# A change to a kernel

A Trainium2 kernel in raw Bass. Each change is traced through the code before it is run; then its result is given, and at the end why.

## The inputs

From the reference program:

~~~python
kernel_name = 'mk_conv_preact_d1_conv_nchw256_3b7cc1'
_drawn_inputs = setup_inputs
def setup_inputs(seed: int = 0):
    np.random.seed(seed)
    _w = jnp.asarray
    def _rec_inputs():
        import jax
        import jax.numpy as jnp
        _gk = jax.random.key(seed)
        x = -0.0003957 + 1 * jax.random.normal(jax.random.fold_in(_gk, 1), (16, 256, 56, 56), jnp.float32)
        return x
    x = _rec_inputs()
    def _L0_conv_setup():
        import jax, jax.numpy as jnp
        import numpy as np
        from jax import lax
        EPS = 0.0001
        K, STRIDE, PAD = (3, 1, 1)
        def _conv_nchw(x, w, stride, pad):
            return lax.conv_general_dilated(x, w, window_strides=(stride, stride), padding=[(pad, pad), (pad, pad)], dimension_numbers=('NCHW', 'OIHW', 'NCHW'))
        key = jax.random.key(seed)
        ks = jax.random.split(key, 6)
        N, C, H, W = (16, 256, 56, 56)
        Cout = 256
        return {'x': jax.random.normal(ks[0], (N, C, H, W), jnp.float32), 'bn_gamma': jax.random.uniform(ks[1], (C,), jnp.float32, 0.5, 1.5), 'bn_beta': jax.random.normal(ks[2], (C,), jnp.float32) * 0.1, 'conv_w': jax.random.normal(ks[3], (Cout, C, K, K), jnp.float32) * (1.0 / np.sqrt(C * K * K)), 'conv_b': jax.random.normal(ks[4], (Cout,), jnp.float32) * 0.01, 'beta_conv_b': jax.random.normal(ks[5], (1,), jnp.float32) * 0.01}
    _L0_conv_all = _L0_conv_setup()
    _L0_conv_in = {k: v for k, v in _L0_conv_all.items() if k in ('bn_gamma', 'bn_beta', 'conv_w', 'conv_b', 'beta_conv_b', )}
    del _L0_conv_all
    return {
        "x": x,
        "L0_conv_bn_gamma": _L0_conv_in["bn_gamma"],
        "L0_conv_bn_beta": _L0_conv_in["bn_beta"],
        "L0_conv_conv_w": _L0_conv_in["conv_w"],
        "L0_conv_conv_b": _L0_conv_in["conv_b"],
        "L0_conv_beta_conv_b": _L0_conv_in["beta_conv_b"],
    }
def setup_inputs(seed=0):
    import zlib
    import numpy as np
    out = dict(_drawn_inputs(seed))
    spreads = {}
    factors = {'L0_conv_conv_b': 8.0}
    for name, (base, spread) in spreads.items():
        noise = np.random.default_rng([zlib.crc32(name.encode()), seed]).standard_normal(out[name].shape)
        drawn = base * np.exp(spread * noise) if base else spread * noise
        out[name] = jnp.asarray(drawn.astype(out[name].dtype))
    for name, factor in factors.items():
        out[name] = (out[name] * factor).astype(out[name].dtype)
    return out
~~~

## The kernel

This version passes the check below. Parts that the changes do not touch are left out, as marked.

~~~python
from contextlib import ExitStack
import concourse.bass as bass
from concourse import mybir
F32 = mybir.dt.float32
F16 = mybir.dt.float16
U32 = mybir.dt.uint32
ALU = mybir.AluOpType
ACT = mybir.ActivationFunctionType
AX = mybir.AxisListType
P = 128
NI, C, H, W = 16, 256, 56, 56
CT = C // P
HR = H // 2
HPX = HR * W
XR = HR + 1
UR = HR + 3
Q = HR // 4
N = Q * W
K6 = 6
G4 = 2 * CT
GROUP = 8
GN_EPS, BN_EPS = 1e-5, 1e-4
VPLANE = {0: 0, 5: 1, 1: 2, 2: 3, 3: 4, 4: 5}
FIRST, SECOND, THIRD = (1, 3), (2, 4), (0, 5)
C_GROUP, C_COUNT = 0, P
C_FOLD = C_COUNT + W
C_WIDTH = C_FOLD + 32
SQ = 32
NB = HPX // SQ
TERMS = tuple((ci, digits, dx) for ci in range(CT) for dx in (1, 0, 2) for digits in range(2))
PIECES = 7
PIECE = H * W // PIECES
LAST_PARTS = ((0, N // 2), (N // 2, N))
def conv_preact(nc, x, w_t, gamma, beta, conv_b, beta_b, consts, sum_rows, map_rows, out):
    x_v = x.rearrange("n (c p) (h r) w -> n c h p (r w)", p=P, h=2)
    out_v = out.rearrange("n (c p) (h r) w -> n c h p (r w)", p=P, h=2)
    x_rows = x.rearrange("n (c p) h w -> n c p (h w)", p=P)
    row_windows = bass.AP(sum_rows.tensor, 0, [[(H + 2) * W, NI], [W, H], [1, 3 * W]])
    w_v = w_t.rearrange("(c p) t o -> p c (t o)", p=P)
    with ExitStack() as ctx:
        def sb(name, shape, dt=F32):
            return ctx.enter_context(nc.sbuf_tensor(name, shape, dt))
        def sem(name):
            return ctx.enter_context(nc.semaphore(name))
        xb = sb("xb", [P, CT, 2, XR * W])
        y = sb("y", [P, G4, HPX])
        U = sb("U", [P, CT, 2, K6, 3, C], F16)
        V = sb("V", [P, 2, CT, K6, 2, N], F16)
        u = sb("u", [P, 2, UR, W], F16)
        T = sb("T", [P, 66, W], F16)
        T8 = sb("T8", [P, HR, W], F16)
        D = sb("D", [P, 2, HR, W], F16)
        r = sb("r", [P, CT, HPX])
        ssum = sb("ssum", [P, HPX])
        quarter = sb("quarter", [P, 2, NB])
        bmap = sb("bmap", [P, 2, HPX])
        sn = sb("sn", [P, 2, 2, 2, N])
        ds = sb("ds", [P, 2, N])
        cs49 = sb("cs49", [NB, 2, SQ])
        crow = sb("crow", [H, 3, W + 2])
        vsum = sb("vsum", [H, W + 2])
        hsum = sb("hsum", [H, 2, W])
        bm = sb("bm", [H, W])
        rcount = sb("rcount", [H, W])
        cst = sb("cst", [P, C_WIDTH])
# ... lines 66 to 74 left out
        AB = sb("AB", [P, NI, 2, CT])
        eps = sb("eps", [P, 2])
        ab = sb("ab", [P, 2, 2, CT])
        spare = ssum[:, :]
        tmp = spare[:, 0:8 * NI * CT].rearrange("p (k s) -> p k s", k=8)
        bnv = spare[:, 8 * NI * CT:8 * (NI + 1) * CT].rearrange("p (k c) -> p k c", k=8)
        scratch = V[:, :, :, :, :, :].rearrange("p a c k h n -> p (a c k h n)").bitcast(F32)
# ... lines 82 to 85 left out
        acc = ctx.enter_context(nc.psum_tensor("acc", [P, 2, 2, 512], F32))
        csum = ctx.enter_context(nc.psum_tensor("csum", [P, 512], F32))
        box = ctx.enter_context(nc.psum_tensor("box", [P, 512], F32))
        w_in = [sem(f"w_in{c}") for c in range(CT)]
        vec_in, cst_in = sem("vec_in"), sem("cst_in")
        x_in = [sem(f"x_in{g}") for g in range(G4)]
# ... lines 92 to 98 left out
        step, dev_ready, grp = sem("step"), sem("dev_ready"), sem("grp")
        var_ready, root_out, coef_ready = (
            sem(s) for s in ("var_ready", "root_out", "coef_ready"))
        pads = sem("pads")
        ab_ready, u_ready, t_ready, t4_ready, t8_ready, cq_done, aq_done, v_ready = (
            sem(s) for s in ("ab_ready", "u_ready", "t_ready", "t4_ready", "t8_ready", "cq_done", "aq_done",
                             "v_ready"))
        quarter_ready = sem("quarter_ready")
        abs_done, q_ready, s_ready, cs_done, cs8_ready, cs_stored, crow_in = (
            sem(s) for s in ("abs_done", "q_ready", "s_ready", "cs_done", "cs8_ready",
                             "cs_stored", "crow_in"))
# ... lines 110 to 113 left out
        first_done, second_done, third_done, snap1, snap2 = (
            sem(s) for s in ("first_done", "second_done", "third_done", "snap1", "snap2"))
        ds_done, mid_done, y03_done, scaled, last_added = (
            sem(s) for s in ("ds_done", "mid_done", "y03_done", "scaled", "last_added"))
        WA = 13
        WP = 15
        def arrived(n):
            return 16 * n + 16
        def at_least(eng, s, value):
            if not (isinstance(value, int) and value <= 0):
                eng.wait_ge(s, value)
        def stat_image(k):
            pair, at = divmod(k, 4)
            return NI - 2 - 2 * pair + (at < 2), int(at < 2), at % 2
        def stat_buffer(a, c):
            if a:
                return y[:, 2 * c:2 * c + 2].rearrange("p g f -> p (g f)")
            return xb[:, c].rearrange("p h f -> p (h f)")[:, 0:H * W]
        def own_rows(g):
            first = W * (g // 2)
            return xb[:, g % 2, g // 2, first:first + HPX]
        def quads(t):
            return t.rearrange("p (q i w) -> p q i w", i=4, w=W)
        def by_row(t):
            return t.rearrange("p (q w) -> p q w", w=W)
        block = ctx.enter_context(nc.Block())
        @block.sync
        def _(sp):
# ... lines 142 to 146 left out
            def load_rows(src, g):
                h = g // 2
                first = (HR - 1) * W * h
                sp.dma_start(xb[:, g % 2, h], src[g % 2, :, first:first + XR * W]).then_inc(x_in[g], 16)
# ... lines 151 to 156 left out
            for c in range(CT):
                sp.wait_ge(stats_read, 2 * NI - 5 + c)
                for g in (c, 2 + c):
                    load_rows(x_rows[0], g)
            def crow_load(m):
                sp.wait_ge(cs8_ready, m + 1)
                sp.dma_start(sum_rows[m, W:W + H * W].rearrange("(h k f) -> k h f", h=2, f=SQ), cs49[:, :, :])\
                  .then_inc(cs_stored, 16)
                sp.wait_ge(cs_stored, 16 * m + 16)
                at_least(sp, vsum_ready, m)
                sp.dma_start(crow[:, :, 1:W + 1], row_windows[m].rearrange("r (k w) -> r k w", w=W))\
                  .then_inc(crow_in, 16)
            def load(n, src, g):
                if g == 3:
                    sp.wait_ge(u_ready, 4 * n + 8)
                if g < 3 or isinstance(n, int) and n == 0:
                    sp.wait_ge(abs_done, 4 * n + g + 5)
                load_rows(src, g)
            def first_load(g):
                sp.wait_ge(u_ready, g + 1)
                sp.wait_ge(abs_done, g + 1)
                load_rows(x_rows[1], g)
            def map_load(n, h):
                if h:
                    at_least(sp, scaled, 4 * n)
                sp.dma_start(bmap[:, h, :],
                             map_rows[n:n + 1, h * HPX:(h + 1) * HPX].to_broadcast([P, HPX]))\
                  .then_inc(bmap_in[h], 16)
            def map_store(n):
                sp.wait_ge(bm_ready, n + 1)
                sp.dma_start(map_rows[n].rearrange("(r w) -> r w", w=W), bm[:, :]).then_inc(bm_stored, 16)
                sp.wait_ge(bm_stored, 16 * n + 16)
            def image(n, ahead=None):
                crow_load(n)
                if ahead is not None:
                    load(n, ahead, 0)
                map_store(n)
                map_load(n, 0)
                if ahead is not None:
                    load(n, ahead, 1)
                map_load(n, 1)
                if ahead is not None:
                    load(n, ahead, 2)
                if ahead is not None:
                    load(n, ahead, 3)
            for g in range(G4):
                first_load(g)
            sp.wait_ge(zeros_in, 16)
            crow_load(0)
            map_store(0)
            map_load(0, 0)
            map_load(0, 1)
            for g in range(G4):
                load(0, x_rows[2], g)
            for n in range(1, NI - 2):
                image(n, x_rows[n + 2])
            image(NI - 2)
            image(NI - 1)
            for k, (lo, hi) in enumerate(LAST_PARTS):
                sp.wait_ge(last_added, k + 1)
                sp.dma_start(out_v[NI - 1, 1, 1][:, 4 * lo:4 * hi], y[:, 3, 4 * lo:4 * hi]).then_inc(last_out[k], 16)
            for g in range(G4):
                sp.wait_ge(y_out[g], 16 * (NI - (g == 3)))
            for k in range(2):
                sp.wait_ge(last_out[k], 16)
# ... lines 222 to 224 left out
            def after_own():
                pool.wait_ge(w_pool, done[0])
            def signal(ins):
                ins.then_inc(w_pool, 1)
                done[0] += 1
# ... lines 230 to 251 left out
            def store(s):
                n, g = divmod(s, G4)
                pool.wait_ge(x_added[g], 16 * n + 16)
                pool.dma_start(out_v[n, g % 2, g // 2], y[:, g]).then_inc(y_out[g], 16)
# ... lines 256 to 263 left out
        def _(act):
# ... lines 265 to 299 left out
            def coefficients(m, a):
                src = AB[:, m:m + 1] if isinstance(m, int) else AB[:, bass.ds(m, 1)]
                nc.scalar.activation(ab[:, a:a + 1], src, ACT.Copy).then_inc(ab_ready, 1)
                act.wait_ge(ab_ready, m + 1)
            def sign(m, a, g):
                s, c = 4 * m + g, g % 2
                act.wait_ge(x_in[g], arrived(m))
                at_least(act, t_ready, s - 1)
                nc.scalar.activation(u[:, g % 2, 1:1 + XR], by_row(xb[:, c, g // 2]),
                                     ACT.Sign, scale=ab[:, a, 0, c:c + 1], bias=ab[:, a, 1, c:c + 1])\
                  .then_inc(u_ready, 1)
            def planes(m, g):
                s, h = 4 * m + g, g // 2
                act.wait_ge(cq_done, s)
                act.wait_ge(aq_done, s)
                act.wait_ge(u_ready, s + 1)
                nc.scalar.activation(T[:, 30:60], u[:, g % 2, h:h + HR + 2], ACT.Relu, scale=2.0).then_inc(t_ready, 1)
                act.wait_ge(t_ready, s + 1)
                nc.scalar.activation(T8[:, :], T[:, 30:30 + HR], ACT.Copy, scale=4.0, bias=-3.0).then_inc(t8_ready, 1)
            def absolute(m, a, g):
                c, h = g % 2, g // 2
                act.wait_ge(x_in[g], arrived(m))
                if g < 3:
                    act.wait_ge(u_ready, 4 * m + g + 1)
                at_least(act, s_ready, 2 * m + h)
                nc.scalar.activation(r[:, c, 0:HPX], own_rows(g), ACT.Abs, scale=ab[:, a, 0, c:c + 1],
                                     bias=ab[:, a, 1, c:c + 1]).then_inc(abs_done, 1)
            def complement(m, h):
                act.wait_ge(abs_done, 4 * m + 2 * h + 2)
                nc.scalar.activation(r[:, 1, 0:HPX], r[:, 1, 0:HPX], ACT.Relu, scale=-1.0, bias=1.0)\
                  .then_inc(q_ready, 1)
            def channel_sums(m):
                act.wait_ge(cs_done, 2 * m + 2)
                at_least(act, cs_stored, 16 * m)
                nc.scalar.activation(cs49[:, :, :].rearrange("p h f -> p (h f)"), csum[0:NB, 0:2 * SQ],
                                     ACT.Copy, bias=float(P)).then_inc(cs8_ready, 1)
            def snapshot(n, g, half):
                s, b = 4 * n + g, g % 2
                act.wait_ge((first_done, second_done)[half], s + 1)
                at_least(act, mid_done, s - 1)
                nc.scalar.activation(sn[:, b, half], acc[:, b, :, 0:N], ACT.Copy, scale=inv_s[:, b:b + 1])\
                  .then_inc((snap1, snap2)[half], 1)
            act.wait_ge(coef_ready, 1)
            act.wait_ge(pads, 5)
            act.wait_ge(scale_ready, 2)
            coefficients(0, 0)
            sign(0, 0, 0)
            sign(0, 0, 1)
            sign(0, 0, 2)
            absolute(0, 0, 0)
# ... lines 350 to 352 left out
            snapshot(0, 0, 0)
            absolute(0, 0, 2)
            absolute(0, 0, 3)
            snapshot(0, 1, 0)
            snapshot(0, 0, 1)
            complement(0, 1)
            coefficients(1, 1)
            sign(1, 1, 0)
            planes(1, 0)
            sign(1, 1, 1)
            snapshot(0, 1, 1)
            channel_sums(0)
            planes(1, 1)
            snapshot(0, 2, 0)
            absolute(1, 1, 0)
            absolute(1, 1, 1)
            complement(1, 0)
            sign(1, 1, 2)
            snapshot(0, 2, 1)
            planes(1, 2)
            snapshot(0, 3, 0)
            sign(1, 1, 3)
            absolute(1, 1, 2)
            absolute(1, 1, 3)
            complement(1, 1)
            def image(n, a):
                for g in range(G4):
                    snapshot(n - 1, 3, 1) if g == 0 else snapshot(n, g - 1, 1)
                    planes(n, 3) if g == 0 else planes(n + 1, g - 1)
                    if g == 0:
                        channel_sums(n)
                        coefficients(n + 1, 1 - a)
                    snapshot(n, g, 0)
                    sign(n + 1, 1 - a, g)
                    for k in ((0,), (1,), (2, 3), ())[g]:
                        absolute(n + 1, 1 - a, k)
                        if k % 2:
                            complement(n + 1, k // 2)
            with act.Fori(0, (NI - 2) // 2) as i:
                image(2 * i + 1, 1)
                image(2 * i + 2, 0)
            for g in range(G4):
                snapshot(NI - 2, 3, 1) if g == 0 else snapshot(NI - 1, g - 1, 1)
                if g == 0:
                    planes(NI - 1, 3)
                    channel_sums(NI - 1)
                snapshot(NI - 1, g, 0)
            snapshot(NI - 1, 3, 1)
        @block.tensor
        def _(pe):
            pe.wait_ge(pads, 2)
            for c in range(CT):
                pe.wait_ge(w_abs, c + 1)
# ... lines 406 to 419 left out
            nc.tensor.matmul(acc[:, 0, 0, 0:NI * CT], grouped, mv[:, :, :, 1].rearrange("p n c -> p (n c)"),
                             start=True, stop=False).then_inc(grp, 1)
            pe.wait_ge(dev_ready, 1)
            nc.tensor.matmul(acc[:, 0, 0, 0:NI * CT], grouped, tmp[:, 1, :], start=False, stop=True)\
              .then_inc(grp, 1)
            def quarter_sums(m, h):
                pe.wait_ge(quarter_ready, 2 * m + h + 1)
                if h == 0:
                    at_least(pe, cs8_ready, m)
                nc.tensor.matmul(csum[0:NB, h * SQ:(h + 1) * SQ], quarter[:, h, :], cst[:, C_FOLD:C_FOLD + SQ],
                                 start=True, stop=True).then_inc(cs_done, 1)
            def products(n, a, g, planes, done, by_channels=False):
                h, co = g // 2, g % 2
                for part in range(CT if by_channels else 1):
                    if by_channels:
                        pe.wait_ge(v_ready, part + 1)
                    for bank, k in enumerate(planes):
                        for i, (ci, digits, dx) in enumerate(TERMS):
                            if by_channels and ci != part:
                                continue
                            lo, hi = max(0, 1 - dx), W - max(0, dx - 1)
                            last = nc.tensor.matmul(
                                by_row(acc[:, g % 2, bank, 0:N])[:, :, lo:hi],
                                U[:, ci, digits, k, dx, co * P:(co + 1) * P],
                                by_row(V[:, a, ci, VPLANE[k], h])[:, :, lo + dx - 1:hi + dx - 1],
                                start=(planes is FIRST and i == 0),
                                stop=(planes is THIRD and i == len(TERMS) - 1), skip_group_check=True)
                last.then_inc(done, 1)
            def first(n, a, g, by_channels=False):
                at_least(pe, y03_done, 4 * n + g - 1)
                products(n, a, g, FIRST, first_done, by_channels)
            def second(n, a, g):
                pe.wait_ge(snap1, 4 * n + g + 1)
                products(n, a, g, SECOND, second_done)
            def third(n, a, g):
                pe.wait_ge(snap2, 4 * n + g + 1)
                products(n, a, g, THIRD, third_done)
            def image(n, a):
                for g in range(G4):
                    if g % 2 == 0:
                        pe.wait_ge(v_ready, 4 * n + 2 + g)
                    first(n, a, g)
                    if g == 0:
                        quarter_sums(n, 0)
                        quarter_sums(n, 1)
                    third(n - 1, 1 - a, 3) if g == 0 else third(n, a, g - 1)
                    second(n, a, g)
            pe.wait_ge(coef_ready, 1)
            pe.wait_ge(root_out, 1)
            pe.wait_ge(var_ready, 1)
            pe.wait_ge(w_pool, WP * CT)
            first(0, 0, 0, by_channels=True)
            first(0, 0, 1)
            second(0, 0, 0)
            third(0, 0, 0)
            second(0, 0, 1)
            quarter_sums(0, 0)
            quarter_sums(0, 1)
            pe.wait_ge(v_ready, 4)
            first(0, 0, 2)
            third(0, 0, 1)
            second(0, 0, 2)
            first(0, 0, 3)
            third(0, 0, 2)
            second(0, 0, 3)
            with pe.Fori(0, (NI - 2) // 2) as i:
                image(2 * i + 1, 1)
                image(2 * i + 2, 0)
            image(NI - 1, 1)
            third(NI - 1, 1, 3)
        @block.vector
        def _(dve):
            steps = [0]
            def chain(ins):
                steps[0] += 1
                ins.then_inc(step, 1)
                dve.wait_ge(step, steps[0])
# ... lines 497 to 590 left out
            nc.vector.tensor_tensor(off, off, vec[:, 1, :], ALU.add)
            chain(nc.vector.tensor_tensor(of_ab(1), of_ab(0), by_c(mg), ALU.mult))
            nc.vector.tensor_tensor(of_ab(1), all_n(off), of_ab(1), ALU.subtract).then_inc(coef_ready, 1)
            def transform(m, a, g):
                c, h, s = g % 2, g // 2, 4 * m + g
                pair = lambda at: T[:, at:at + 62].rearrange("p (j r) w -> p j r w", j=2)[:, :, 0:28:4]
                rows = lambda t, at: t.rearrange("p (q i) w -> p i q w", i=4)[:, at:at + 2]
                both = lambda at: D[:, :, at:HR:4]
                vk = lambda first, step: V[:, a, c, first:first + step + 1:step, h].rearrange(
                    "p k (q w) -> p k q w", w=W)
                at_least(dve, v_ready, s)
                at_least(dve, cq_done, s)
                if isinstance(m, int) and m == 0:
                    dve.wait_ge(u_ready, s + 1)
                    nc.vector.tensor_scalar(T[:, 30:60], u[:, g % 2, h:h + HR + 2], 0.0, 2.0, ALU.max, ALU.mult)\
                      .then_inc(t_ready, 1)
                dve.wait_ge(t_ready, s + 1)
                nc.vector.tensor_scalar(T[:, 1:28:2], T[:, 31:58:2], 2.0, None, ALU.mult).then_inc(t4_ready, 1)
                if isinstance(m, int) and m == 0:
                    nc.vector.tensor_scalar(T8[:, :], T[:, 30:30 + HR], 4.0, 3.0, ALU.mult, ALU.subtract)\
                      .then_inc(t8_ready, 1)
                dve.wait_ge(t4_ready, s + 1)
                nc.vector.tensor_tensor(rows(D[:, 1], 1), pair(3), pair(1), ALU.subtract).then_inc(aq_done, 1)
                dve.wait_ge(t8_ready, s + 1)
                nc.vector.tensor_tensor(D[:, 0], T[:, 32:32 + HR], T8[:, :], ALU.subtract).then_inc(cq_done, 1)
                if not (isinstance(m, int) and m <= 1):
                    dve.wait_ge(third_done, 4 * m - 6 + 2 * h)
                dve.wait_ge(cq_done, s + 1)
                nc.vector.tensor_tensor(vk(0, 1), rows(D[:, 0], 2), rows(D[:, 0], 0), ALU.subtract)
                dve.wait_ge(aq_done, s + 1)
                nc.vector.tensor_tensor(vk(2, 2), both(2), both(1), ALU.add)
                nc.vector.tensor_tensor(vk(3, 2), both(2), both(1), ALU.subtract).then_inc(v_ready, 1)
            def pair_sum(m, h):
                dve.wait_ge(abs_done, 4 * m + 2 * h + 1)
                dve.wait_ge(q_ready, 2 * m + h + 1)
                at_least(dve, quarter_ready, 2 * m + h)
                nc.vector.scalar_tensor_tensor(out=ssum[:, :], in0=r[:, 0, 0:HPX], scalar=1.0, in1=r[:, 1, 0:HPX],
                                               op0=ALU.min, op1=ALU.subtract).then_inc(s_ready, 1)
            def fold(m, h):
                dve.wait_ge(s_ready, 2 * m + h + 1)
                at_least(dve, cs_done, 2 * m)
                nc.vector.tensor_reduce(quarter[:, h, :], ssum[:, :].rearrange("p (b i) -> p b i", i=SQ), AX.X,
                                        ALU.add, apply_transpose=True).then_inc(quarter_ready, 1)
            def beta_map(n):
                dve.wait_ge(crow_in, 16 * n + 16)
                nc.vector.tensor_reduce(vsum[:, :], crow[:, :, :].rearrange("r k w -> r w k"), AX.X, ALU.add)\
                  .then_inc(vsum_ready, 1)
                dve.wait_ge(vsum_ready, n + 1)
                nc.vector.tensor_tensor(hsum[:, 0, :], vsum[:, 0:W], vsum[:, 1:W + 1], ALU.add).then_inc(hpart, 1)
                dve.wait_ge(hpart, n + 1)
                nc.vector.tensor_tensor(hsum[:, 1, :], hsum[:, 0, :], vsum[:, 2:W + 2], ALU.add)\
                  .then_inc(hsum_ready, 1)
                dve.wait_ge(hsum_ready, n + 1)
                at_least(dve, bm_stored, 16 * n)
                nc.vector.scalar_tensor_tensor(out=bm[:, :], in0=hsum[:, 1, :], scalar=bb[0:H, :], in1=rcount[:, :],
                                               op0=ALU.add, op1=ALU.mult).then_inc(bm_ready, 1)
            def mid(n, g):
                s, b = 4 * n + g, g % 2
                dve.wait_ge(snap2, s + 1)
                at_least(dve, y03_done, s)
                nc.vector.scalar_tensor_tensor(out=ds[:, :, :], in0=sn[:, b, 0], scalar=2.0, in1=sn[:, b, 1],
                                               op0=ALU.mult, op1=ALU.subtract).then_inc(ds_done, 1)
                at_least(dve, y_out[g], 16 * n)
                dve.wait_ge(ds_done, s + 1)
                yq = quads(y[:, g])
                nc.vector.scalar_tensor_tensor(out=yq[:, :, 1], in0=by_row(sn[:, b, 1, 1]), scalar=2.0,
                                               in1=by_row(ds[:, 0]), op0=ALU.mult, op1=ALU.add)
                nc.vector.scalar_tensor_tensor(out=yq[:, :, 2], in0=by_row(ds[:, 1]), scalar=4.0,
                                               in1=by_row(sn[:, b, 1, 0]), op0=ALU.mult, op1=ALU.add)\
                  .then_inc(mid_done, 1)
            def ends(n, g):
                s, b = 4 * n + g, g % 2
                dve.wait_ge(third_done, s + 1)
                for k, scale in ((0, inv_s), (1, inv_8)):
                    ins = nc.vector.scalar_tensor_tensor(
                        out=quads(y[:, g])[:, :, 3 * k], in0=by_row(acc[:, b, k, 0:N]), scalar=scale[:, b:b + 1],
                        in1=by_row(ds[:, 1 - k]), op0=ALU.mult, op1=ALU.add)
                ins.then_inc(y03_done, 1)
            def finish(n, g, part=None):
                s, b, h = 4 * n + g, g % 2, g // 2
                lo, hi = (4 * at for at in part or (0, N))
                dve.wait_ge(mid_done, s + 1)
                dve.wait_ge(y03_done, s + 1)
                dve.wait_ge(bmap_in[h], 16 * n + 16)
                nc.vector.scalar_tensor_tensor(out=y[:, g, lo:hi], in0=y[:, g, lo:hi], scalar=vec[:, 2, b:b + 1],
                                               in1=bmap[:, h, lo:hi], op0=ALU.add, op1=ALU.mult).then_inc(scaled, 1)
# ... lines 677 to 680 left out
                  .then_inc(last_added, 1)
            dve.wait_ge(w_pool, WP * CT)
            dve.wait_ge(coef_ready, 1)
            transform(0, 0, 0)
            transform(0, 0, 1)
            transform(0, 0, 2)
            pair_sum(0, 0)
            fold(0, 0)
            transform(0, 0, 3)
            pair_sum(0, 1)
            mid(0, 0)
            ends(0, 0)
            fold(0, 1)
            mid(0, 1)
            transform(1, 1, 0)
            beta_map(0)
            ends(0, 1)
            pair_sum(1, 0)
            transform(1, 1, 1)
            mid(0, 2)
            fold(1, 0)
            transform(1, 1, 2)
            ends(0, 2)
            pair_sum(1, 1)
            fold(1, 1)
            finish(0, 0)
            def image(n, a, prep=True):
                before = lambda g, back: (n, g - back) if g >= back else (n - 1, 4 + g - back)
                for g in range(G4):
                    if prep:
                        finish(*before(g, 3))
                    else:
                        for late in ((3,), (3, 2), (2,), (2,))[g]:
                            finish(*before(g, late))
                    if prep and g == 3:
                        pair_sum(n + 1, 1)
                    if prep and g == 2:
                        fold(n + 1, 0)
                    if g == 0:
                        transform(n, a, 3)
                    elif prep:
                        transform(n + 1, 1 - a, g - 1)
                    mid(*before(g, 1))
                    ends(*before(g, 1))
                    if g == 0:
                        beta_map(n)
                    if prep and g == 1:
                        pair_sum(n + 1, 0)
                    if prep and g == 3:
                        fold(n + 1, 1)
            with dve.Fori(0, (NI - 2) // 2) as i:
                image(2 * i + 1, 1)
                image(2 * i + 2, 0)
            image(NI - 1, 1, prep=False)
            finish(NI - 1, 2)
            mid(NI - 1, 3)
            ends(NI - 1, 3)
            for k in range(2):
                finish(NI - 1, 3, LAST_PARTS[k])
                add_last(k)
def kernel(x, L0_conv_bn_gamma, L0_conv_bn_beta, L0_conv_conv_w, L0_conv_conv_b, L0_conv_beta_conv_b):
# ... lines 742 to 744 left out
    def column(v):
        return np.ascontiguousarray(np.asarray(v).reshape(CT, P).T)
# ... lines 747 to 751 left out
    rows = np.arange(H)
# ... lines 753 to 765 left out
    args = {name: nc.dram_tensor(name, v.shape, F32, kind="ExternalInput").ap() for name, v in arrays.items()}
    sum_rows = nc.dram_tensor("sum_rows", (NI, (H + 2) * W), F32, kind="Internal").ap()
    map_rows = nc.dram_tensor("map_rows", (NI, H * W), F32, kind="Internal").ap()
    out = nc.dram_tensor("out", (NI, C, H, W), F32, kind="ExternalOutput").ap()
# ... lines 770 to 774 left out
~~~

## The check

Each version is built for the chip and then run in the instruction-level simulator with its race detector on. The run must end, and the outputs must be finite and agree with the reference within bounds. A version can fail by a data race, a semaphore race, a deadlock, NaN or inf, wrong values, a read of memory that it has not written, or a refusal by the build. The simulator fills memory that was never written with NaN and refuses most reads of bytes that still belong to an earlier tile.

## Change 1, to the kernel above

~~~diff
--- before.py
+++ after.py
@@ -56,7 +56,7 @@
         bmap = sb("bmap", [P, 2, HPX])
         sn = sb("sn", [P, 2, 2, 2, N])
         ds = sb("ds", [P, 2, N])
-        cs49 = sb("cs49", [NB, 2, SQ])
+        cs98 = sb("cs98", [2 * NB, SQ])
         crow = sb("crow", [H, 3, W + 2])
         vsum = sb("vsum", [H, W + 2])
         hsum = sb("hsum", [H, 2, W])
@@ -75,6 +75,8 @@
         AB = sb("AB", [P, NI, 2, CT])
         eps = sb("eps", [P, 2])
         ab = sb("ab", [P, 2, 2, CT])
+        neg_b = sb("neg_b", [P, 1])
+        D00 = sn[:, 1].rearrange("p k b n -> p (k b n)").bitcast(F16).rearrange("p (j r w) -> p j r w", j=2, w=W)
         spare = ssum[:, :]
         tmp = spare[:, 0:8 * NI * CT].rearrange("p (k s) -> p k s", k=8)
         bnv = spare[:, 8 * NI * CT:8 * (NI + 1) * CT].rearrange("p (k c) -> p k c", k=8)
@@ -100,9 +102,10 @@
         var_ready, root_out, coef_ready = (
             sem(s) for s in ("var_ready", "root_out", "coef_ready"))
         pads = sem("pads")
-        ab_ready, u_ready, t_ready, t4_ready, t8_ready, cq_done, aq_done, v_ready = (
-            sem(s) for s in ("ab_ready", "u_ready", "t_ready", "t4_ready", "t8_ready", "cq_done", "aq_done",
+        ab_ready, u0_ready, u_ready, t_ready, t4_ready, t8_ready, cq_done, aq_done, v_ready = (
+            sem(s) for s in ("ab_ready", "u0_ready", "u_ready", "t_ready", "t4_ready", "t8_ready", "cq_done", "aq_done",
                              "v_ready"))
+        v_first = sem("v_first")
         quarter_ready = sem("quarter_ready")
         abs_done, q_ready, s_ready, cs_done, cs8_ready, cs_stored, crow_in = (
             sem(s) for s in ("abs_done", "q_ready", "s_ready", "cs_done", "cs8_ready",
@@ -160,20 +163,21 @@
                     load_rows(x_rows[0], g)
             def crow_load(m):
                 sp.wait_ge(cs8_ready, m + 1)
-                sp.dma_start(sum_rows[m, W:W + H * W].rearrange("(h k f) -> k h f", h=2, f=SQ), cs49[:, :, :])\
+                sp.dma_start(sum_rows[m, W:W + H * W].rearrange("(k f) -> k f", f=SQ), cs98[:, :])\
                   .then_inc(cs_stored, 16)
                 sp.wait_ge(cs_stored, 16 * m + 16)
                 at_least(sp, vsum_ready, m)
                 sp.dma_start(crow[:, :, 1:W + 1], row_windows[m].rearrange("r (k w) -> r k w", w=W))\
                   .then_inc(crow_in, 16)
             def load(n, src, g):
-                if g == 3:
-                    sp.wait_ge(u_ready, 4 * n + 8)
-                if g < 3 or isinstance(n, int) and n == 0:
-                    sp.wait_ge(abs_done, 4 * n + g + 5)
+                sp.wait_ge(u_ready, 4 * n + g + 4)
+                sp.wait_ge(abs_done, 4 * n + g + 5)
                 load_rows(src, g)
             def first_load(g):
-                sp.wait_ge(u_ready, g + 1)
+                if g:
+                    sp.wait_ge(u_ready, g)
+                else:
+                    sp.wait_ge(u0_ready, 1)
                 sp.wait_ge(abs_done, g + 1)
                 load_rows(x_rows[1], g)
             def map_load(n, h):
@@ -186,32 +190,35 @@
                 sp.wait_ge(bm_ready, n + 1)
                 sp.dma_start(map_rows[n].rearrange("(r w) -> r w", w=W), bm[:, :]).then_inc(bm_stored, 16)
                 sp.wait_ge(bm_stored, 16 * n + 16)
-            def image(n, ahead=None):
+            def image(n, ahead):
+                load(n, ahead, 0)
                 crow_load(n)
-                if ahead is not None:
-                    load(n, ahead, 0)
+                load(n, ahead, 1)
                 map_store(n)
                 map_load(n, 0)
-                if ahead is not None:
-                    load(n, ahead, 1)
                 map_load(n, 1)
-                if ahead is not None:
-                    load(n, ahead, 2)
-                if ahead is not None:
-                    load(n, ahead, 3)
+                load(n, ahead, 2)
+                load(n, ahead, 3)
+            def last_maps(n):
+                crow_load(n)
+                map_store(n)
+                map_load(n, 0)
+                map_load(n, 1)
             for g in range(G4):
                 first_load(g)
+            load(0, x_rows[2], 0)
+            load(0, x_rows[2], 1)
             sp.wait_ge(zeros_in, 16)
             crow_load(0)
             map_store(0)
             map_load(0, 0)
             map_load(0, 1)
-            for g in range(G4):
-                load(0, x_rows[2], g)
+            load(0, x_rows[2], 2)
+            load(0, x_rows[2], 3)
             for n in range(1, NI - 2):
                 image(n, x_rows[n + 2])
-            image(NI - 2)
-            image(NI - 1)
+            last_maps(NI - 2)
+            last_maps(NI - 1)
             for k, (lo, hi) in enumerate(LAST_PARTS):
                 sp.wait_ge(last_added, k + 1)
                 sp.dma_start(out_v[NI - 1, 1, 1][:, 4 * lo:4 * hi], y[:, 3, 4 * lo:4 * hi]).then_inc(last_out[k], 16)
@@ -308,19 +315,13 @@
                 nc.scalar.activation(u[:, g % 2, 1:1 + XR], by_row(xb[:, c, g // 2]),
                                      ACT.Sign, scale=ab[:, a, 0, c:c + 1], bias=ab[:, a, 1, c:c + 1])\
                   .then_inc(u_ready, 1)
-            def planes(m, g):
-                s, h = 4 * m + g, g // 2
-                act.wait_ge(cq_done, s)
-                act.wait_ge(aq_done, s)
-                act.wait_ge(u_ready, s + 1)
-                nc.scalar.activation(T[:, 30:60], u[:, g % 2, h:h + HR + 2], ACT.Relu, scale=2.0).then_inc(t_ready, 1)
-                act.wait_ge(t_ready, s + 1)
-                nc.scalar.activation(T8[:, :], T[:, 30:30 + HR], ACT.Copy, scale=4.0, bias=-3.0).then_inc(t8_ready, 1)
             def absolute(m, a, g):
                 c, h = g % 2, g // 2
                 act.wait_ge(x_in[g], arrived(m))
-                if g < 3:
-                    act.wait_ge(u_ready, 4 * m + g + 1)
+                if isinstance(m, int) and 4 * m + g == 0:
+                    act.wait_ge(u0_ready, 1)
+                elif g < 3:
+                    act.wait_ge(u_ready, 4 * m + g)
                 at_least(act, s_ready, 2 * m + h)
                 nc.scalar.activation(r[:, c, 0:HPX], own_rows(g), ACT.Abs, scale=ab[:, a, 0, c:c + 1],
                                      bias=ab[:, a, 1, c:c + 1]).then_inc(abs_done, 1)
@@ -329,21 +330,21 @@
                 nc.scalar.activation(r[:, 1, 0:HPX], r[:, 1, 0:HPX], ACT.Relu, scale=-1.0, bias=1.0)\
                   .then_inc(q_ready, 1)
             def channel_sums(m):
-                act.wait_ge(cs_done, 2 * m + 2)
+                act.wait_ge(cs_done, m + 1)
                 at_least(act, cs_stored, 16 * m)
-                nc.scalar.activation(cs49[:, :, :].rearrange("p h f -> p (h f)"), csum[0:NB, 0:2 * SQ],
-                                     ACT.Copy, bias=float(P)).then_inc(cs8_ready, 1)
+                nc.scalar.activation(cs98[:, :], csum[0:2 * NB, 0:SQ], ACT.Copy, bias=float(P)).then_inc(cs8_ready, 1)
             def snapshot(n, g, half):
                 s, b = 4 * n + g, g % 2
                 act.wait_ge((first_done, second_done)[half], s + 1)
                 at_least(act, mid_done, s - 1)
+                if isinstance(n, int) and s == 1:
+                    act.wait_ge(v_ready, 1)
                 nc.scalar.activation(sn[:, b, half], acc[:, b, :, 0:N], ACT.Copy, scale=inv_s[:, b:b + 1])\
                   .then_inc((snap1, snap2)[half], 1)
             act.wait_ge(coef_ready, 1)
             act.wait_ge(pads, 5)
             act.wait_ge(scale_ready, 2)
             coefficients(0, 0)
-            sign(0, 0, 0)
             sign(0, 0, 1)
             sign(0, 0, 2)
             absolute(0, 0, 0)
@@ -353,37 +354,34 @@
             snapshot(0, 0, 0)
             absolute(0, 0, 2)
             absolute(0, 0, 3)
+            complement(0, 1)
+            snapshot(0, 0, 1)
             snapshot(0, 1, 0)
-            snapshot(0, 0, 1)
-            complement(0, 1)
             coefficients(1, 1)
             sign(1, 1, 0)
-            planes(1, 0)
             sign(1, 1, 1)
             snapshot(0, 1, 1)
-            channel_sums(0)
-            planes(1, 1)
-            snapshot(0, 2, 0)
             absolute(1, 1, 0)
             absolute(1, 1, 1)
+            snapshot(0, 2, 0)
+            channel_sums(0)
             complement(1, 0)
             sign(1, 1, 2)
             snapshot(0, 2, 1)
-            planes(1, 2)
+            sign(1, 1, 3)
             snapshot(0, 3, 0)
-            sign(1, 1, 3)
             absolute(1, 1, 2)
             absolute(1, 1, 3)
             complement(1, 1)
             def image(n, a):
                 for g in range(G4):
                     snapshot(n - 1, 3, 1) if g == 0 else snapshot(n, g - 1, 1)
-                    planes(n, 3) if g == 0 else planes(n + 1, g - 1)
                     if g == 0:
+                        coefficients(n + 1, 1 - a)
+                    sign(n + 1, 1 - a, g)
+                    snapshot(n, g, 0)
+                    if g == 1:
                         channel_sums(n)
-                        coefficients(n + 1, 1 - a)
-                    snapshot(n, g, 0)
-                    sign(n + 1, 1 - a, g)
                     for k in ((0,), (1,), (2, 3), ())[g]:
                         absolute(n + 1, 1 - a, k)
                         if k % 2:
@@ -393,10 +391,9 @@
                 image(2 * i + 2, 0)
             for g in range(G4):
                 snapshot(NI - 2, 3, 1) if g == 0 else snapshot(NI - 1, g - 1, 1)
+                snapshot(NI - 1, g, 0)
                 if g == 0:
-                    planes(NI - 1, 3)
                     channel_sums(NI - 1)
-                snapshot(NI - 1, g, 0)
             snapshot(NI - 1, 3, 1)
         @block.tensor
         def _(pe):
@@ -422,18 +419,18 @@
             pe.wait_ge(dev_ready, 1)
             nc.tensor.matmul(acc[:, 0, 0, 0:NI * CT], grouped, tmp[:, 1, :], start=False, stop=True)\
               .then_inc(grp, 1)
-            def quarter_sums(m, h):
-                pe.wait_ge(quarter_ready, 2 * m + h + 1)
-                if h == 0:
-                    at_least(pe, cs8_ready, m)
-                nc.tensor.matmul(csum[0:NB, h * SQ:(h + 1) * SQ], quarter[:, h, :], cst[:, C_FOLD:C_FOLD + SQ],
-                                 start=True, stop=True).then_inc(cs_done, 1)
-            def products(n, a, g, planes, done, by_channels=False):
+            def quarter_sums(m):
+                pe.wait_ge(quarter_ready, 2 * m + 2)
+                at_least(pe, cs8_ready, m)
+                nc.tensor.matmul(csum[0:2 * NB, 0:SQ], quarter[:, :, :].rearrange("p h b -> p (h b)"),
+                                 cst[:, C_FOLD:C_FOLD + SQ], start=True, stop=True).then_inc(cs_done, 1)
+            def products(n, a, g, planes, done, by_channels=False, banks=(0, 1)):
                 h, co = g // 2, g % 2
                 for part in range(CT if by_channels else 1):
                     if by_channels:
-                        pe.wait_ge(v_ready, part + 1)
-                    for bank, k in enumerate(planes):
+                        pe.wait_ge(v_first, part + 1)
+                    for bank in banks:
+                        k = planes[bank]
                         for i, (ci, digits, dx) in enumerate(TERMS):
                             if by_channels and ci != part:
                                 continue
@@ -444,48 +441,53 @@
                                 by_row(V[:, a, ci, VPLANE[k], h])[:, :, lo + dx - 1:hi + dx - 1],
                                 start=(planes is FIRST and i == 0),
                                 stop=(planes is THIRD and i == len(TERMS) - 1), skip_group_check=True)
-                last.then_inc(done, 1)
-            def first(n, a, g, by_channels=False):
-                at_least(pe, y03_done, 4 * n + g - 1)
-                products(n, a, g, FIRST, first_done, by_channels)
+                if 1 in banks:
+                    last.then_inc(done, 1)
+            def first(n, a, g, by_channels=False, banks=(0, 1)):
+                if 0 in banks:
+                    at_least(pe, y03_done, 4 * n + g - 1)
+                products(n, a, g, FIRST, first_done, by_channels, banks)
             def second(n, a, g):
                 pe.wait_ge(snap1, 4 * n + g + 1)
                 products(n, a, g, SECOND, second_done)
-            def third(n, a, g):
+            def third(n, a, g, banks=(0, 1)):
                 pe.wait_ge(snap2, 4 * n + g + 1)
-                products(n, a, g, THIRD, third_done)
-            def image(n, a):
+                products(n, a, g, THIRD, third_done, banks=banks)
+            def image(n, a, sums_at, split_at=None):
                 for g in range(G4):
                     if g % 2 == 0:
                         pe.wait_ge(v_ready, 4 * n + 2 + g)
                     first(n, a, g)
-                    if g == 0:
-                        quarter_sums(n, 0)
-                        quarter_sums(n, 1)
-                    third(n - 1, 1 - a, 3) if g == 0 else third(n, a, g - 1)
+                    if g == sums_at:
+                        quarter_sums(n)
+                    banks = (0,) if g == split_at else (0, 1)
+                    third(n - 1, 1 - a, 3) if g == 0 else third(n, a, g - 1, banks)
                     second(n, a, g)
+                    if g == split_at:
+                        third(n, a, g - 1, (1,))
             pe.wait_ge(coef_ready, 1)
             pe.wait_ge(root_out, 1)
             pe.wait_ge(var_ready, 1)
             pe.wait_ge(w_pool, WP * CT)
             first(0, 0, 0, by_channels=True)
-            first(0, 0, 1)
+            first(0, 0, 1, banks=(0,))
+            pe.wait_ge(v_ready, 2)
             second(0, 0, 0)
+            first(0, 0, 1, banks=(1,))
             third(0, 0, 0)
             second(0, 0, 1)
-            quarter_sums(0, 0)
-            quarter_sums(0, 1)
             pe.wait_ge(v_ready, 4)
             first(0, 0, 2)
+            quarter_sums(0)
             third(0, 0, 1)
             second(0, 0, 2)
             first(0, 0, 3)
             third(0, 0, 2)
             second(0, 0, 3)
             with pe.Fori(0, (NI - 2) // 2) as i:
-                image(2 * i + 1, 1)
-                image(2 * i + 2, 0)
-            image(NI - 1, 1)
+                image(2 * i + 1, 1, 1)
+                image(2 * i + 2, 0, 1)
+            image(NI - 1, 1, 0, split_at=3)
             third(NI - 1, 1, 3)
         @block.vector
         def _(dve):
@@ -591,35 +593,48 @@
             nc.vector.tensor_tensor(off, off, vec[:, 1, :], ALU.add)
             chain(nc.vector.tensor_tensor(of_ab(1), of_ab(0), by_c(mg), ALU.mult))
             nc.vector.tensor_tensor(of_ab(1), all_n(off), of_ab(1), ALU.subtract).then_inc(coef_ready, 1)
-            def transform(m, a, g):
-                c, h, s = g % 2, g // 2, 4 * m + g
+            def rows(t, at):
+                return t.rearrange("p (q i) w -> p i q w", i=4)[:, at:at + 2]
+            def v_planes(a, g, first, step):
+                return V[:, a, g % 2, first:first + step + 1:step, g // 2].rearrange("p k (q w) -> p k q w", w=W)
+            def differences(m, g, d):
+                h, s = g // 2, 4 * m + g
                 pair = lambda at: T[:, at:at + 62].rearrange("p (j r) w -> p j r w", j=2)[:, :, 0:28:4]
-                rows = lambda t, at: t.rearrange("p (q i) w -> p i q w", i=4)[:, at:at + 2]
-                both = lambda at: D[:, :, at:HR:4]
-                vk = lambda first, step: V[:, a, c, first:first + step + 1:step, h].rearrange(
-                    "p k (q w) -> p k q w", w=W)
-                at_least(dve, v_ready, s)
                 at_least(dve, cq_done, s)
-                if isinstance(m, int) and m == 0:
-                    dve.wait_ge(u_ready, s + 1)
-                    nc.vector.tensor_scalar(T[:, 30:60], u[:, g % 2, h:h + HR + 2], 0.0, 2.0, ALU.max, ALU.mult)\
-                      .then_inc(t_ready, 1)
+                if isinstance(m, int) and s == 0:
+                    dve.wait_ge(u0_ready, 1)
+                else:
+                    dve.wait_ge(u_ready, s)
+                nc.vector.tensor_scalar(T[:, 30:60], u[:, g % 2, h:h + HR + 2], 0.0, 2.0, ALU.max, ALU.mult)\
+                  .then_inc(t_ready, 1)
                 dve.wait_ge(t_ready, s + 1)
                 nc.vector.tensor_scalar(T[:, 1:28:2], T[:, 31:58:2], 2.0, None, ALU.mult).then_inc(t4_ready, 1)
-                if isinstance(m, int) and m == 0:
-                    nc.vector.tensor_scalar(T8[:, :], T[:, 30:30 + HR], 4.0, 3.0, ALU.mult, ALU.subtract)\
-                      .then_inc(t8_ready, 1)
+                nc.vector.tensor_scalar(T8[:, :], T[:, 30:30 + HR], 4.0, 3.0, ALU.mult, ALU.subtract)\
+                  .then_inc(t8_ready, 1)
                 dve.wait_ge(t4_ready, s + 1)
-                nc.vector.tensor_tensor(rows(D[:, 1], 1), pair(3), pair(1), ALU.subtract).then_inc(aq_done, 1)
+                nc.vector.tensor_tensor(rows(d[:, 1], 1), pair(3), pair(1), ALU.subtract).then_inc(aq_done, 1)
                 dve.wait_ge(t8_ready, s + 1)
-                nc.vector.tensor_tensor(D[:, 0], T[:, 32:32 + HR], T8[:, :], ALU.subtract).then_inc(cq_done, 1)
+                nc.vector.tensor_tensor(d[:, 0], T[:, 32:32 + HR], T8[:, :], ALU.subtract).then_inc(cq_done, 1)
+            def first_planes(m, a, g, d):
+                dve.wait_ge(cq_done, 4 * m + g + 1)
+                dve.wait_ge(aq_done, 4 * m + g + 1)
+                return nc.vector.tensor_tensor(v_planes(a, g, 2, 2), d[:, :, 2:HR:4], d[:, :, 1:HR:4], ALU.add)
+            def other_planes(m, a, g, d):
+                nc.vector.tensor_tensor(v_planes(a, g, 3, 2), d[:, :, 2:HR:4], d[:, :, 1:HR:4], ALU.subtract)
+                nc.vector.tensor_tensor(v_planes(a, g, 0, 1), rows(d[:, 0], 2), rows(d[:, 0], 0), ALU.subtract)\
+                  .then_inc(v_ready, 1)
+            def transform(m, a, g):
+                at_least(dve, v_ready, 4 * m + g)
+                differences(m, g, D)
                 if not (isinstance(m, int) and m <= 1):
-                    dve.wait_ge(third_done, 4 * m - 6 + 2 * h)
-                dve.wait_ge(cq_done, s + 1)
-                nc.vector.tensor_tensor(vk(0, 1), rows(D[:, 0], 2), rows(D[:, 0], 0), ALU.subtract)
-                dve.wait_ge(aq_done, s + 1)
-                nc.vector.tensor_tensor(vk(2, 2), both(2), both(1), ALU.add)
-                nc.vector.tensor_tensor(vk(3, 2), both(2), both(1), ALU.subtract).then_inc(v_ready, 1)
+                    dve.wait_ge(third_done, 4 * m - 6 + 2 * (g // 2))
+                first_planes(m, a, g, D)
+                other_planes(m, a, g, D)
+            def sign_first():
+                dve.wait_ge(x_in[0], 16)
+                chain(nc.vector.tensor_scalar(neg_b[:, :], AB[:, 0, 1, 0:1], -1.0, None, ALU.mult))
+                nc.vector.tensor_scalar(u[:, 0, 1:1 + XR], by_row(xb[:, 0, 0]), AB[:, 0, 0, 0:1], neg_b[:, 0:1],
+                                        ALU.mult, ALU.is_gt).then_inc(u0_ready, 1)
             def pair_sum(m, h):
                 dve.wait_ge(abs_done, 4 * m + 2 * h + 1)
                 dve.wait_ge(q_ready, 2 * m + h + 1)
@@ -628,7 +643,7 @@
                                                op0=ALU.min, op1=ALU.subtract).then_inc(s_ready, 1)
             def fold(m, h):
                 dve.wait_ge(s_ready, 2 * m + h + 1)
-                at_least(dve, cs_done, 2 * m)
+                at_least(dve, cs_done, m)
                 nc.vector.tensor_reduce(quarter[:, h, :], ssum[:, :].rearrange("p (b i) -> p b i", i=SQ), AX.X,
                                         ALU.add, apply_transpose=True).then_inc(quarter_ready, 1)
             def beta_map(n):
@@ -681,58 +696,73 @@
                   .then_inc(last_added, 1)
             dve.wait_ge(w_pool, WP * CT)
             dve.wait_ge(coef_ready, 1)
-            transform(0, 0, 0)
-            transform(0, 0, 1)
-            transform(0, 0, 2)
+            sign_first()
+            differences(0, 0, D00)
+            first_planes(0, 0, 0, D00).then_inc(v_first, 1)
+            differences(0, 1, D)
+            first_planes(0, 0, 1, D).then_inc(v_first, 1)
+            other_planes(0, 0, 0, D00)
+            other_planes(0, 0, 1, D)
             pair_sum(0, 0)
             fold(0, 0)
+            transform(0, 0, 2)
+            mid(0, 0)
             transform(0, 0, 3)
+            ends(0, 0)
             pair_sum(0, 1)
-            mid(0, 0)
-            ends(0, 0)
             fold(0, 1)
             mid(0, 1)
             transform(1, 1, 0)
+            ends(0, 1)
             beta_map(0)
-            ends(0, 1)
-            pair_sum(1, 0)
             transform(1, 1, 1)
             mid(0, 2)
+            pair_sum(1, 0)
+            ends(0, 2)
+            finish(0, 0)
             fold(1, 0)
             transform(1, 1, 2)
-            ends(0, 2)
             pair_sum(1, 1)
-            fold(1, 1)
-            finish(0, 0)
-            def image(n, a, prep=True):
+            def image(n, a):
                 before = lambda g, back: (n, g - back) if g >= back else (n - 1, 4 + g - back)
                 for g in range(G4):
-                    if prep:
-                        finish(*before(g, 3))
-                    else:
-                        for late in ((3,), (3, 2), (2,), (2,))[g]:
-                            finish(*before(g, late))
-                    if prep and g == 3:
+                    finish(*before(g, 3))
+                    mid(*before(g, 1))
+                    if g == 2:
+                        fold(n + 1, 0)
+                    if g == 3:
                         pair_sum(n + 1, 1)
-                    if prep and g == 2:
-                        fold(n + 1, 0)
+                    ends(*before(g, 1))
                     if g == 0:
                         transform(n, a, 3)
-                    elif prep:
+                        fold(n, 1)
+                    else:
+                        if g == 1:
+                            beta_map(n)
                         transform(n + 1, 1 - a, g - 1)
-                    mid(*before(g, 1))
-                    ends(*before(g, 1))
-                    if g == 0:
-                        beta_map(n)
-                    if prep and g == 1:
+                    if g == 1:
                         pair_sum(n + 1, 0)
-                    if prep and g == 3:
-                        fold(n + 1, 1)
             with dve.Fori(0, (NI - 2) // 2) as i:
                 image(2 * i + 1, 1)
                 image(2 * i + 2, 0)
-            image(NI - 1, 1, prep=False)
-            finish(NI - 1, 2)
+            last = NI - 1
+            fold(last, 1)
+            finish(last - 1, 1)
+            mid(last - 1, 3)
+            ends(last - 1, 3)
+            transform(last, 1, 3)
+            beta_map(last)
+            finish(last - 1, 2)
+            mid(last, 0)
+            ends(last, 0)
+            finish(last - 1, 3)
+            mid(last, 1)
+            ends(last, 1)
+            finish(last, 0)
+            mid(last, 2)
+            finish(last, 1)
+            ends(last, 2)
+            finish(last, 2)
             mid(NI - 1, 3)
             ends(NI - 1, 3)
             for k in range(2):
~~~

### Trace

1. The hunks in order.
- `cs49` [49,2,32] becomes `cs98` [98,32]. `neg_b` [P,1] is added, and `D00` is an fp16 view of `sn[:, 1]`. Semaphores `u0_ready` and `v_first` are added.
- SP: `crow_load` layout, waits of `load`/`first_load`, order inside `image`, `last_maps`.
- ACT: `planes` and `sign(0,0,0)` removed; waits of `absolute`, `channel_sums` and `snapshot`; order.
- PE: one `quarter_sums` per image, `v_first`, bank splits in `products`, places in `image`.
- DVE: `transform` split into `differences`, `first_planes`, `other_planes`; `sign_first`; `fold` wait; prologue, loop and tail order.

2. `u_ready` counts. ACT no longer signs group 0, so sign s=4m+g leaves `u_ready` at s.
- `differences` waits `u_ready, s` (or `u0_ready` at s=0).
- `load(n, src, g)` overwrites group s=4(n+1)+g, waiting `u_ready, 4*n+g+4` and `abs_done, 4*n+g+5`: exactly that sign and that Abs.
- `first_load(0)` uses `u0_ready, 1`; `first_load(3)` uses 3 and `abs_done` 4.
All agree with the shifted count.

3. Is `u` overwritten early? `sign` waits `t_ready, s - 1`, which is the T read of s-2. `sign(0,0,2)` needs `t_ready` 1 from `differences(0,0)`, which also follows the DVE write of slot 0. `t_ready`, `t4_ready` and `t8_ready` now come from DVE alone, once per s. T and T8 reuse waits `cq_done, s`. The earlier aq read is waited by `aq_done` in `first_planes`.

4. `sign_first` legality and value. `AB[:, 0, 0, 0:1]` and `neg_b` are both fp32 [P,1], so they have the same dtype, as the Trainium skill's Vector engine page requires of two pointer scalars. `chain` orders `neg_b` before its use, and `x_in[0]` 16 orders xb. The result is 1 where A·x > -b; after `ALU.max` with 0 and times 2 this equals the old Sign path except on a rounding tie. Fp16 holds it exactly.

5. Pad row of `u`. `differences(0,0)` reads `u[:, 0, 0:30]`, and `sign_first` writes rows 1 to 29, so row 0 must come from a pad write. Formerly this was ordered through ACT's `act.wait_ge(pads, 5)`. DVE now has only `w_pool, WP * CT`, `coef_ready` and its own signals before that read. The pad writer is in left-out lines, so whether it precedes those on DVE or Pool cannot be settled here. For group 1 onward ACT's wait still leads. This is a residual risk, not a finding.

6. `D00` space and lifetime. `sn[:, 1]` has 2·2·392 = 1568 fp32 = 3136 fp16, and D needs 2·28·56 = 3136. The next write there is `snapshot(0,1,0)`, which waits `v_ready, 1`. That is raised by the last D00 reader, the second op of `other_planes(0,0,0,D00)`; the Trainium skill calls the Vector queue strict FIFO. `snapshot(0,0,*)` writes `sn[:, 0]`. Only rows 1 and 2 of each four of `d[:, 1]` are written, and `first_planes`/`other_planes` read only those. D is untouched between `differences(0,1,D)` and `other_planes(0,0,1,D)`; `transform(0,0,2)` then waits `v_ready` 2.

7. V planes. FIRST=(1,3) maps to VPLANE 2 and 4, which `first_planes` writes (2:5:2). SECOND maps to 3 and 5, and THIRD to 0 and 1, both in `other_planes`. PE's first products wait `v_first` 1, then 2. `first(0,0,1,banks=(0,))` needs both channels' planes 2 and 4, already covered. `v_ready` 2 precedes `second(0,0,0)`. Each bank's start falls at ci=0, i=0. `first_done` rises only when bank 1 is issued, after bank 0, and matmuls complete in order.

8. Channel sums. lhsT is `quarter` as [128,98], rhs [128,32], output `csum[0:98, 0:32]`, inside one bank and starting at partition 0. Row h·49+b gives the same DRAM order as the old `(h k f)`. `quarter_sums(m)` waits `quarter_ready` 2m+2 and `cs8_ready` m. `fold` waits `cs_done, m`, and ACT waits `cs_done, m + 1`. One increment per image matches all three.

9. Prologue deadlock check (ACT lines 350 to 352 are left out; later waits imply Abs 1, the first complement and sign 3 there).
- DVE runs group 0 without ACT, so ACT's sign 2 gets `t_ready` 1.
- `pair_sum(0,0)` precedes Abs 2's `s_ready` 1; then `snapshot(0,0,1)` feeds `mid(0,0)`.
- `transform(0,0,3)` gives `t_ready` 4 before `mid(0,1)`, so ACT passes `sign(1,1,1)` and reaches `snapshot(0,1,1)`.
- `beta_map(0)` needs `crow_in`: SP first does `load(0,..,1)`, with `u_ready` 5 and `abs_done` 6. ACT meets those before `channel_sums(0)`, whose `cs_done` 1 follows `fold(0,1)`. `snapshot(0,2,0)` ahead of it needs `first_done` 3 and `mid_done` 1, both available.
- `sign(1,1,3)` needs `t_ready` 6 from `transform(1,1,1)`. `finish(0,0)` follows `beta_map(0)`.
No cycle appears.

10. Loop, n=1. DVE g0: `ends(0,3)`, after `mid(0,3)`, uses PE's `third(0,..,3)`, with `v_ready` 6 already present; then `transform(1,1,3)` and `fold(1,1)` (`quarter_ready` 4).
- PE's `quarter_sums(1)` at g=1 therefore has its input before DVE waits `ends(1,0)`. Indeed DVE g1 `ends(1,0)` needs `third(1,0)`, behind that sum, and the fold is earlier on DVE.
- ACT g1: `sign(2,1)` needs `t_ready` 8 (group 7), then `channel_sums(1)`. SP's `load(1,..,0)` needs `u_ready` 8 and `abs_done` 9, and `crow_load(1)` follows, then `beta_map(1)`.
- ACT g2: `sign(2,2)` needs `t_ready` 9 from `transform(2,0,0)`, after `beta_map(1)`. DVE's `mid(1,1)` at g2 wants `snapshot(1,1,1)`, which ACT issues before that sign.
- `transform(2,0,0)` needs `third_done` 2. `mid(1,2)` needs ACT past Abs 2 and 3, whose `s_ready` 5 came at g1.
A middle n shifts every count by 4 (or 2, or 1), so it repeats.

11. `bmap` overwrite. `map_load(n,0)` has no `scaled` wait; it follows `bm_ready` n+1. `beta_map(n)` is now at g1, after `finish(n-1,1)` at g0. Half 1 waits `scaled` 4n, given by `finish(n-1,3)` at g2. SP then does `load(n,..,2)`, and nothing at DVE g0 to g2 needs that later load.

12. Tail. `fold(15,1)` waits `cs_done` 15 and comes first, so PE's `quarter_sums(15)` at `sums_at` 0 gets `quarter_ready` 32 before `third(14,..,3)`. `transform(15,1,3)` follows with `third_done` 56 and gives `v_ready` 64. `channel_sums(15)` stands after `snapshot(15,0,0)`, whose `mid_done` 59 is present. At `split_at=3`, third bank 0 of group 62, second of 63, then third bank 1 raises `third_done` 63. `second(15,..,3)` needs `snap1` 64, whose snapshot needs only `first_done` 64 and `mid_done` 62. `ends(15,2)` waits for the late increment without blocking that chain. `finish` runs in group order, so `scaled` keeps its order; `add_last` is left out.

13. Forecast. No cycle, stale count or wrong layout was found. The riskiest visible new access is `D00` over `sn[:, 1]`, closed by `act.wait_ge(v_ready, 1)`. The unseen pad writer of step 5 keeps a modest chance of a race. The version is expected to pass.

Verdict before the run: it passes the check (chance of passing: 85 in 100).

### Result

The version passed the check.

## Why change 1 passed

A near version deadlocked:

~~~text
DeadlockException: Deadlock detected!
simulate(): machine quiescent with 40 timeline(s) still parked — deadlock:
  core 0 I-1027: parked on SemWait { wait: SyncWait { sync_type: semaphore, id: 140, ant_name: Some("u_ready"), wait_mode: sem_ge_reg, wait_value: None, wait_reg: Some("Activation_tmp_1024") }, receive_overhead_ns: 4 }
  core 0 I-171: parked on SemWait { wait: SyncWait { sync_type: semaphore, id: 140, ant_name: Some("u_ready"), wait_mode: sem_ge_imm, wait_value: Some(11), wait_reg: None }, receive_overhead_ns: 0 }
[cut]
~~~

From that version to this one:

~~~diff
--- before.py
+++ after.py
@@ -321,5 +321,5 @@
                 if isinstance(m, int) and 4 * m + g == 0:
                     act.wait_ge(u0_ready, 1)
-                else:
+                elif g < 3:
                     act.wait_ge(u_ready, 4 * m + g)
                 at_least(act, s_ready, 2 * m + h)
~~~

The place most easily broken is the guard in `absolute`. The loop's ACT order is `((0,), (1,), (2, 3), ())[g]`: at g=2 it issues `absolute(n + 1, 1 - a, 3)`, and only at g=3 `sign(n + 1, 1 - a, 3)`, which alone brings `u_ready` to 4m+3. The line `elif g < 3:` leaves that early Abs without a `u_ready` wait.

The near version had `else:`. On the first loop trip (n=1, m=2), ACT would wait for `u_ready` 11 before Abs 3, while the 11th increment comes from its own later sign. The `wait_reg` named `Activation_tmp_1024` is likely this wait. The parked immediate 11 is likely SP's `load(1, ..., 3)`, since 4+3+4=11; it is a consequence. The prologue could not show this, because `sign(1,1,3)` stands before `absolute(1,1,3)`.

Dropping the wait is safe: Sign and Abs both only read `xb`, `x_in[g]` covers arrival, and `load` waits for both `u_ready, 4 * n + g + 4` and `abs_done, 4 * n + g + 5` before overwriting. The deciding rule, from the code and message, is that an in-order queue cannot pass a wait whose only increment it issues later. The kernel before the change kept the same exemption with `if g < 3:`.

On a chip. No chip run of this version is shown, and a pass in the simulator leaves that open.

The trace in hindsight. The forecast was right. Steps 2 and 10 came nearest: step 2 matched both reload waits, and step 10 put Abs 2 and 3 at g2 but tested only `s_ready` 5. Neither said that Abs 3 precedes sign 3 and must not wait for `u_ready` 11.

A false phrase, in step 10: "shifts every count by 4 (or 2, or 1)"; `crow_in` and `x_in` advance by 16 per image. The cycle argument is unharmed. Step 7 overstates one need: `first(0, 0, 1, banks=(0,))` takes only `FIRST[0]`, so it reads plane 2 of both channels and not plane 4; the waits cover both anyway. Step 5's "only" leaves out the `dve.wait_ge(x_in[0], 16)` of `sign_first`, which step 4 names, and the DVE waits in left-out lines.

Step 9 inferred the order at left-out ACT lines. Step 5 left the pad writer open and step 12 left `add_last` open; the simulator reported no fault in either, though their lines remain unseen.

To carry over. When an engine's operations are reordered or a semaphore's count is shifted, check each wait against the position of its increment on the same queue in the loop body, since a prologue with another order can hide a self-wait.
